# A change to a kernel

A Trainium2 kernel in Tile for eight cores. Each change is traced through the code before it is run; then its result is given, and at the end why.

## The inputs

From the reference program:

~~~python
kernel_name = 'mk_sandwich_d2_jaxref_r4_d745db'
~~~

The reference program's inputs, by name, type and shape, before any split over the cores:

~~~text
L0_attn_x: bfloat16 [4, 1024, 256]
L0_attn_wq: bfloat16 [256, 256]
L0_attn_bq: bfloat16 [256]
L0_attn_wk: bfloat16 [256, 256]
L0_attn_bk: bfloat16 [256]
L0_attn_wv: bfloat16 [256, 256]
L0_attn_bv: bfloat16 [256]
L0_attn_wo: bfloat16 [256, 256]
L0_attn_bo: bfloat16 [256]
L0_ffn_sg_w: bfloat16 [512, 256]
L0_ffn_su_w: bfloat16 [512, 256]
L0_ffn_sd_w: bfloat16 [256, 512]
L0_ffn_router_w: bfloat16 [8, 256]
L0_ffn_routing_bias: bfloat16 [8]
L0_ffn_wg: bfloat16 [8, 512, 256]
L0_ffn_wu: bfloat16 [8, 512, 256]
L0_ffn_wd: bfloat16 [8, 256, 512]
L1_attn_Wq: bfloat16 [256, 256]
L1_attn_bq: bfloat16 [256]
L1_attn_Wk: bfloat16 [256, 64]
L1_attn_bk: bfloat16 [64]
L1_attn_Wv: bfloat16 [256, 64]
L1_attn_bv: bfloat16 [64]
L1_attn_Wo: bfloat16 [256, 256]
L1_attn_bo: bfloat16 [256]
L1_ffn_gate_w: bfloat16 [8, 256]
L1_ffn_W1: bfloat16 [8, 384, 256]
L1_ffn_W2: bfloat16 [8, 256, 192]
L1_ffn_Ws1: bfloat16 [768, 256]
L1_ffn_Ws2: bfloat16 [256, 384]
~~~

## The kernel

This version passes the check below. Parts that the changes do not touch are left out, as marked.

~~~python
import concourse.bass as bass
import concourse.tile as tile
from concourse import mybir
from concourse.masks import make_identity
BF = mybir.dt.bfloat16
F32 = mybir.dt.float32
ALU = mybir.AluOpType
ACT = mybir.ActivationFunctionType
AX = mybir.AxisListType
RG = [list(range(8))]
SHIFT = 160.0
def input_shard_spec():
    r8 = ("core_a", "core_b", "hbm")
    r4 = ("core_a", "core_b")
    return {
        "L0_attn_x": (None, r8, None),
        "L0_ffn_wg": (r8, None, None),
        "L0_ffn_wu": (r8, None, None),
        "L0_ffn_wd": (r8, None, None),
        "L0_ffn_sg_w": (r4, "hbm"),
        "L0_ffn_su_w": (r4, "hbm"),
        "L0_ffn_sd_w": ("hbm", r4),
# ... lines 23 to 25 left out
def kernel(tc, ins, outs):
    nc = tc.nc
    out = outs[0]
    with tc.sbuf_pool(name="cst", bufs=1) as cst, tc.sbuf_pool(name="wk", bufs=2) as wk, tc.sbuf_pool(
        name="wk3", bufs=3
    ) as wk3, tc.psum_pool(name="psc", bufs=2) as psc, tc.psum_pool(name="pgen", bufs=2) as pgen, tc.psum_pool(
        name="pacc", bufs=1
    ) as pacc, tc.psum_pool(name="pav", bufs=1) as pav:
        def ct(shape, dt, name):
            return cst.tile(shape, dt, name=name)
        with tc.manual_schedule():
            emit(tc, nc, ins, out, cst, wk, wk3, psc, pgen, pacc, pav)
def emit(tc, nc, ins, out, cst, wk, wk3, psc, pgen, pacc, pav):
    def ct(shape, dt, name):
        return cst.tile(shape, dt, name=name)
    kp = "(k p) n -> p k n"
    DMA = nc.sync.dma_start
    x0 = ct([128, 4, 256], BF, "x0")
    wkv = ct([128, 2, 512], BF, "wkv")
    bkvr = ct([1, 512], BF, "bkvr")
    bqr = ct([1, 256], BF, "bqr")
    bor = ct([1, 256], BF, "bor")
# ... lines 48 to 58 left out
    sgu = ct([128, 3, 128], BF, "sgu")
    wg = ct([128, 4, 256], BF, "wg")
    wu = ct([128, 4, 256], BF, "wu")
    wd = ct([128, 2, 512], BF, "wd")
# ... lines 63 to 95 left out
    ident = ct([128, 128], BF, "ident")
    make_identity(nc, ident[:])
    ones = ct([1, 512], BF, "ones")
# ... lines 99 to 109 left out
    wo0f = ct([128, 2, 256], F32, "wo0f")
    wq1 = ct([128, 2, 4, 4, 32], BF, "wq1")
    wk1 = ct([128, 2, 4, 32], BF, "wk1")
    def gen(dt=F32, n=512):
        return pgen.tile([128, n], dt, name="gen")
    def sct():
        return psc.tile([128, 1024], F32, name="sc")
    def transp(dst, src, np_=128):
        nc.tensor.transpose(dst, src, ident[0:np_, 0:np_])
    def copy(act, o, s):
        if act:
            nc.scalar.copy(o, s)
        else:
            nc.vector.tensor_copy(o, s)
    def stats(src):
        st = wk3.tile([128, 6], F32, name="st")
        mv = wk3.tile([128, 2], F32, name="mv")
        ve = wk3.tile([128, 1], F32, name="ve")
        rs = wk3.tile([128, 1], F32, name="rs")
        nc.vector.bn_stats(st[:], src)
        nc.vector.bn_aggr(mv[:], st[:])
        nc.gpsimd.tensor_scalar(ve[:], mv[:, 1:2], 1e-5, 1.0, ALU.add, ALU.mult)
        nc.gpsimd.tensor_tensor(rs[:], ve[:], nhalf[:], ALU.pow)
        return mv, rs
    def ln_tile(dst, src, mv, rs):
        nc.vector.tensor_scalar(dst, src, mv[:, 0:1], rs[:], ALU.subtract, ALU.mult)
    def drain(g):
        for _ in g:
            pass
    def seq(*gs):
        for g in gs:
            yield from g
    def weave(main, side, ratio):
        acc = 0.0
        live = True
        for _ in main:
            acc += ratio
            while live and acc >= 1:
                acc -= 1
                live = next(side, "end") != "end"
            yield
        yield from side
    xT0 = ct([128, 2, 512], BF, "xT0")
    kvc = ct([128, 4, 2, 17], F32, "kvc")
    qT0 = ct([128, 2, 512], F32, "qT0")
    xn0 = [wk3.tile([128, 256], BF, name="xn") for _ in range(2)]
    ln0 = [stats(x0[:, b, :]) for b in range(3)]
    def l0_in(b):
        if b == 1:
            ln0.append(stats(x0[:, 3, :]))
        xn = wk3.tile([128, 256], BF, name="xn")
        ln_tile(xn[:], x0[:, b, :], *ln0[b])
        tp = gen(BF, 1024)
        for kk in range(2):
            transp(tp[:, kk * 128 : kk * 128 + 128], xn[:, kk * 128 : kk * 128 + 128])
        nc.scalar.copy(
            xT0[:, :, b * 128 : b * 128 + 128], tp[:, 0:256].rearrange("p (k t) -> p k t", k=2)
        )
    def l0_kv(b):
        ps = sct()
        for kk in range(2):
            nc.tensor.matmul(
                ps[:, 0:512], xT0[:, kk, b * 128 : b * 128 + 128], wkv[:, kk, :], start=kk == 0, stop=False
            )
        nc.tensor.matmul(ps[:, 0:512], ones[:, 0:128], bkvr[:], start=False, stop=True)
        kf = wk.tile([128, 256], BF, name="kf")
        vf = wk.tile([128, 2, 129], BF, name="vf")
        mn = wk.tile([128, 256], F32, name="mn")
        ex = wk.tile([128, 256], F32, name="ex")
        nc.gpsimd.memset(vf[:, :, 128:129], 1.0)
        nc.scalar.activation(mn[:], ps[:, 0:256], ACT.Relu, scale=-1.0)
        nc.scalar.activation(ex[:], mn[:], ACT.Exp, scale=-1.0)
        nc.scalar.copy(vf[:, :, 0:128], ps[:, 256:512].rearrange("p (j n) -> p j n", j=2))
        nc.vector.scalar_tensor_tensor(kf[:], ps[:, 0:256], 0.0, ex[:], ALU.max, ALU.add)
        return ps, kf, vf
    def l0_state(b, ps, kf, vf):
        for j in range(2):
            nc.tensor.matmul(
                ps[:, 512 + j * 129 : 641 + j * 129],
                kf[:, j * 128 : j * 128 + 128],
                vf[:, j, :],
                start=j == 0,
                stop=True,
                skip_group_check=True,
            )
        tm = wk.tile([128, 2, 8, 16], F32, name="tm")
        p3 = ps[:, 512:770].rearrange("p (j n) -> p j n", j=2)
        nc.vector.tensor_tensor(
            tm[:],
            p3[:, :, 0:128].rearrange("p j (h e) -> p j h e", e=16),
            mask[:].unsqueeze(1).unsqueeze(3).to_broadcast([128, 2, 8, 16]),
            ALU.mult,
        )
        nc.vector.reduce_sum(kvc[:, b, :, 0:16], tm[:].rearrange("p j h e -> p j e h"), axis=AX.X)
        nc.vector.tensor_copy(kvc[:, b, :, 16], p3[:, :, 128])
    def l0_q(j):
        ps = gen()
        js = slice(j * 128, j * 128 + 128)
        for kk in range(2):
            nc.tensor.matmul(ps[:], wq0[:, kk, js], xT0[:, kk, :], start=kk == 0, stop=False)
        nc.tensor.matmul(ps[:], bqr[:, js], ones[:], start=False, stop=True)
        mq = wk.tile([128, 512], F32, name="wb")
        eq = wk.tile([128, 512], F32, name="wb1")
        nc.scalar.activation(mq[:], ps[:], ACT.Relu, scale=-1.0)
        nc.scalar.activation(eq[:], mq[:], ACT.Exp, scale=-1.0)
        nc.vector.scalar_tensor_tensor(qT0[:, j, :], ps[:], 0.0, eq[:], ALU.max, ALU.add)
    l0_in(0)
    l0_in(1)
    held = None
    for b in range(4):
        cur = l0_kv(b)
        if b + 2 < 4:
            l0_in(b + 2)
        if held:
            l0_state(b - 1, *held)
        held = cur
    l0_state(3, *held)
    kva = ct([128, 8, 136], F32, "evl")
    with tc.collective(replica_groups=RG, shared_outs=[kva[:]], sems=1) as cc:
        (rsem,) = cc.sems
        inc = cc.remote_dma_broadcast_einops(
            kva[:], kvc[:].rearrange("p b j e -> p (b j e)"), remote_sem=rsem, repeat="R p f -> S p R f"
        )
        cc.wait_inc(rsem, inc, acquire=[kva[:]])
    mysh = ct([128, 384], BF, "mysh")
    evsh = ct([128, 8, 384], BF, "evsh")
    myw = [ct([128, 768], BF, "myw%d" % i) for i in range(4)]
    evw = [ct([128, 8, 768], BF, "evw%d" % i) for i in range(4)]
    myl = ct([128, 1280], BF, "myl")
    def gather(dst, src):
        with tc.collective(replica_groups=RG, shared_outs=[dst[:]], sems=1) as cc:
            (rsem,) = cc.sems
            inc = cc.remote_dma_broadcast_einops(dst[:], src[:], remote_sem=rsem, repeat="R p f -> S p R f")
            cc.wait_inc(rsem, inc, acquire=[dst[:]])
    def w0_share():
        ps = gen(BF, 1024)
        for a in range(3):
            transp(ps[:, a * 128 : a * 128 + 128], sgu[:, a, :])
        nc.scalar.copy(mysh[:, 0:128], ps[:, 0:128])
        nc.scalar.mul(mysh[:, 128:256], ps[:, 128:256], 0.5)
        nc.scalar.copy(mysh[:, 256:384], ps[:, 256:384])
    def w0_expert(i):
        ps = gen(BF, 1024)
        for kk in range(2):
            ks = slice(kk * 128, kk * 128 + 128)
            transp(ps[:, kk * 128 : kk * 128 + 128], wg[:, i, ks])
            transp(ps[:, 256 + kk * 128 : 384 + kk * 128], wu[:, i, ks])
            transp(ps[:, 512 + kk * 128 : 640 + kk * 128], wd[:, kk, i * 128 : i * 128 + 128])
        copy(i % 2 == 0, myw[i][:], ps[:, 0:768])
    l0_q(0)
    w0_share()
    l0_q(1)
    for i in range(4):
        w0_expert(i)
    with tc.collective(
        replica_groups=RG, shared_outs=[evsh[:]] + [e[:] for e in evw], sems=5
    ) as cc:
        incs = []
        for k, (d, s) in enumerate([(evsh, mysh)] + list(zip(evw, myw))):
# ... lines 269 to 275 left out
    rwT = ct([128, 2, 8], F32, "rwT")
    gwT = ct([128, 2, 8], F32, "gwT")
    ps = gen(BF, 1024)
    for kk in range(2):
        ks = slice(kk * 128, kk * 128 + 128)
        transp(ps[:, kk * 8 : kk * 8 + 8], rw[:, ks], 8)
        transp(ps[:, 16 + kk * 8 : 24 + kk * 8], gw[:, ks], 8)
    nc.scalar.copy(rwT[:].rearrange("p k e -> p (k e)"), ps[:, 0:16])
    nc.scalar.copy(gwT[:].rearrange("p k e -> p (k e)"), ps[:, 16:32])
    nc.scalar.copy(wo0f[:], wo0[:])
    xr = ct([128, 4, 256], F32, "xr")
    xT = ct([128, 2, 512], BF, "xT")
    def chain(b, src, xin, rT, lg_of, act):
        mv1, rs1 = stats(src)
        yield
        t = wk.tile([128, 256], F32, name="ct")
        nmr = wk.tile([128, 1], F32, name="nmr")
        nc.vector.scalar_tensor_tensor(t[:], src, rs1[:], xin, ALU.mult, ALU.add)
        nc.vector.scalar_tensor_tensor(nmr[:], mv1[:, 0:1], -1.0, rs1[:], ALU.mult, ALU.mult)
        mv2, rs2 = stats(t[:])
        nc.gpsimd.tensor_scalar(xr[:, b, :], t[:], 1.0, nmr[:], ALU.mult, ALU.add)
        yield
        bt = slice(b * 128, b * 128 + 128)
        if rT is None:
            xf = wk.tile([128, 256], BF, name="xfb")
            ln_tile(xf[:], t[:], mv2, rs2)
            yield
            ps = gen(BF, 1024)
            for kk in range(2):
                transp(ps[:, kk * 128 : kk * 128 + 128], xf[:, kk * 128 : kk * 128 + 128])
            copy(act, xT[:, :, bt], ps[:, 0:256].rearrange("p (k t) -> p k t", k=2))
            yield
            return
        xf = wk.tile([128, 256], F32, name="xf")
        ln_tile(xf[:], t[:], mv2, rs2)
        yield
        ps = gen()
        for kk in range(2):
            nc.tensor.transpose(ps[:, kk * 128 : kk * 128 + 128], xf[:, kk * 128 : kk * 128 + 128], identf[:])
        xTf = wk.tile([128, 2, 128], F32, name="tm")
        nc.vector.tensor_copy(xTf[:], ps[:, 0:256].rearrange("p (k t) -> p k t", k=2))
        nc.gpsimd.tensor_copy(xT[:, :, bt], xTf[:])
        yield
        ps = gen()
        for kk in range(2):
            nc.tensor.matmul(ps[:, 0:8], xTf[:, kk, :], rT[:, kk, :], start=kk == 0, stop=kk == 1)
        yield from lg_of(b, ps[:, 0:8])
    xw, wbs = {}, {}
    wts0 = [ct([128, 8], BF, "wts%d" % b) for b in range(4)]
    def bcast_w(dst, lhs, act):
        n = len(lhs)
        for q in range(0, n, 4):
            m = min(4, n - q)
            ps = gen()
            for k in range(m):
                nc.tensor.matmul(
                    ps[:, k * 128 : k * 128 + 128], lhs[q + k], ident[:], start=k == 0, stop=True, skip_group_check=True
                )
            copy(act, dst[:, q : q + m, :].rearrange("p e t -> p (e t)"), ps[:, 0 : m * 128])
            yield
    def small(n, dt=F32):
        return wk.tile([128, 8], dt, name=n)
    def route0(act):
        def f(b, lp):
            lg, th, pr, pm, m8 = small("lg"), small("th8"), small("pr"), small("pm"), small("m8")
            sm = wk.tile([128, 1], F32, name="sm")
            wts = wts0[b]
            nc.vector.tensor_tensor(lg[:], lp, rb[:], ALU.add)
            nc.scalar.activation(th[:], lg[:], ACT.Tanh, scale=0.5)
            nc.vector.max(m8[:], lg[:])
            yield
            nc.vector.tensor_scalar(pr[:], th[:], 1.0, None, ALU.add)
            nc.vector.scalar_tensor_tensor(pm[:], lg[:], m8[:, 1:2], pr[:], ALU.is_ge, ALU.mult)
            nc.vector.reduce_sum(sm[:], pm[:], axis=AX.X)
            nc.vector.reciprocal(sm[:], sm[:])
            nc.vector.tensor_scalar(wts[:], pm[:], sm[:], 0.5, ALU.mult, ALU.mult)
            yield
        return f
    def scale_x(b, act):
        wb = wk.tile([128, 8, 128], BF, name="wb")
        yield from bcast_w(wb, [wts0[b][:, e : e + 1].to_broadcast([128, 128]) for e in range(8)], act)
        xw[b] = wk.tile([128, 8, 2, 128], BF, name="xw")
        for e in range(8):
            nc.gpsimd.tensor_tensor(
                xw[b][:, e, :, :],
                xT[:, :, b * 128 : b * 128 + 128],
                wb[:, e : e + 1, :].to_broadcast([128, 2, 128]),
                ALU.mult,
            )
            if e % 2:
                yield
    def route1(act):
        def f(b, lp):
            lg, pr, pm, m8, nm = small("lg"), small("pr"), small("pm"), small("m8"), small("th8")
            sm = wk.tile([128, 1], F32, name="sm")
            wts = small("wts", BF)
            nc.vector.tensor_copy(lg[:], lp)
            nc.vector.max(m8[:], lg[:])
            nc.vector.tensor_scalar(nm[:], lg[:], m8[:, 0:1], None, ALU.subtract)
            nc.scalar.activation(pr[:], nm[:], ACT.Exp)
            yield
            nc.vector.reduce_sum(sm[:], pr[:], axis=AX.X)
            nc.vector.scalar_tensor_tensor(pm[:], lg[:], m8[:, 1:2], pr[:], ALU.is_ge, ALU.mult)
            nc.vector.reciprocal(sm[:], sm[:])
            nc.vector.tensor_scalar(wts[:], pm[:], sm[:], 0.5, ALU.mult, ALU.mult)
            wr = wk.tile([128, 8, 64], BF, name="wr")
            nc.gpsimd.tensor_copy(wr[:], wts[:].unsqueeze(2).to_broadcast([128, 8, 64]))
            yield
            lhs = []
            for p in range(4):
                for k in range(2):
                    lhs.append(wts[:, 2 * p + k : 2 * p + k + 1].to_broadcast([128, 128]))
                lhs.append(wr[:, 2 * p : 2 * p + 2, :].rearrange("p a c -> p (a c)"))
            wbs[b] = wk.tile([128, 12, 128], BF, name="wb1")
            yield from bcast_w(wbs[b], lhs, act)
        return f
    def ffn(units, silu, tiles, acc):
        n = len(units)
        hs = {}
        def gu(t):
            gl, ul, sc, _ = units[t]
            w = len(gl) * 128
            ps = tiles(t)
            first = True
            for side, lst in ((0, gl), (1, ul)):
                for s, (l0, l1, r0, r1) in enumerate(lst):
                    o = ps[:, side * w + s * 128 : side * w + s * 128 + 128]
                    nc.tensor.matmul(o, l0, r0, start=first, stop=False, skip_group_check=True)
                    nc.tensor.matmul(o, l1, r1, start=False, stop=True, skip_group_check=True)
                    first = False
            aa = wk3.tile([128, 256], BF, name="aa")
            hh = wk3.tile([128, 256], BF, name="hh")
            if silu:
                nc.scalar.activation(aa[:, 0:w], ps[:, 0:w], ACT.Silu)
            else:
                th = wk3.tile([128, 256], BF, name="th")
                nc.scalar.activation(th[:, 0:w], ps[:, 0:w], ACT.Tanh, scale=0.5)
                nc.vector.scalar_tensor_tensor(aa[:, 0:w], th[:, 0:w], 1.0, ps[:, 0:w], ALU.add, ALU.mult)
            if sc is not None:
                nc.gpsimd.tensor_tensor(aa[:, 0:w], aa[:, 0:w], sc, ALU.mult)
            if silu:
                nc.vector.scalar_tensor_tensor(hh[:, 0:w], aa[:, 0:w], 2.0, ps[:, w : 2 * w], ALU.mult, ALU.mult)
            else:
                nc.vector.tensor_tensor(hh[:, 0:w], aa[:, 0:w], ps[:, w : 2 * w], ALU.mult)
            hs[t] = hh
        def down(t):
            ds = units[t][3]
            hh = hs.pop(t)
            for s, d in enumerate(ds):
                nc.tensor.matmul(
                    acc[:],
                    hh[:, s * 128 : s * 128 + 128],
                    d,
                    start=(t == 0 and s == 0),
                    stop=(t == n - 1 and s == len(ds) - 1),
                    skip_group_check=True,
                )
        gu(0)
        yield
        for t in range(1, n):
            gu(t)
            if t >= 2:
                down(t - 2)
            yield
        down(n - 2)
        yield
        down(n - 1)
    def gen_tiles(t):
        return gen()
    def mix_tiles(t):
        return gen() if t % 2 else sct()
    accs = {}
    def ffn0(b, silu, tiles):
        bt = slice(b * 128, b * 128 + 128)
        x0r = (xT[:, 0, bt], xT[:, 1, bt])
        units = []
        for ip in range(2):
            g, u, d = [], [], []
            for i in (2 * ip, 2 * ip + 1):
                g.append((evsh[:, 2 * i, 0:128], evsh[:, 2 * i + 1, 0:128]) + x0r)
                u.append((evsh[:, 2 * i, 128:256], evsh[:, 2 * i + 1, 128:256]) + x0r)
                d.append(evsh[:, 2 * i : 2 * i + 2, 256:384])
            units.append((g, u, None, d))
        for ip in range(2):
            for e in range(8):
                xe = (xw[b][:, e, 0, :], xw[b][:, e, 1, :])
                g, u, d = [], [], []
                for i in (2 * ip, 2 * ip + 1):
                    W = evw[i]
                    g.append((W[:, e, 0:128], W[:, e, 128:256]) + x0r)
                    u.append((W[:, e, 256:384], W[:, e, 384:512]) + xe)
                    d.append(W[:, e, 512:768])
                units.append((g, u, None, d))
        accs[b] = pacc.tile([128, 256], F32, name="acc")
        yield from ffn(units, silu, tiles, accs[b])
    KV = ct([128, 8, 136], F32, "KV")
    def l0_out(b, act):
        kvs = wk.tile([128, 2, 17], F32, name="kvs")
# ... lines 474 to 489 left out
            ALU.mult,
        )
        yield
        ps = sct()
        for j in range(2):
            nc.tensor.matmul(
                ps[:, j * 136 : j * 136 + 136],
                qT0[:, j, b * 128 : b * 128 + 128],
# ... lines 498 to 503 left out
        zz = wk.tile([128, 2, 8], F32, name="zz")
        z = wk.tile([128, 2, 8], F32, name="z")
# ... lines 506 to 508 left out
        att = wk.tile([128, 256], F32, name="mn")
# ... lines 510 to 516 left out
        tp = gen()
        for j in range(2):
            nc.tensor.transpose(tp[:, j * 128 : j * 128 + 128], att[:, j * 128 : j * 128 + 128], identf[:])
        aT = wk.tile([128, 256], F32, name="ex")
        copy(act, aT[:], tp[:, 0:256])
        yield
        for j in range(2):
            nc.tensor.matmul(ps[:, 512:768], aT[:, j * 128 : j * 128 + 128], wo0f[:, j, :], start=j == 0, stop=False)
        nc.tensor.matmul(ps[:, 512:768], ones[:, 0:128], bor[:], start=False, stop=True)
        yield
        yield from chain(b, ps[:, 512:768], x0[:, b, :], rwT, route0(act), act)
    bq1T = ct([128, 4], F32, "bq1T")
    bk1T = ct([128, 1], F32, "bk1T")
    s4 = ct([128, 4, 256], F32, "s4")
    kve, q1 = {}, {}
    def att_setup():
        nc.gpsimd.memset(wq1[:], 0.0)
        nc.gpsimd.memset(wk1[:], 0.0)
        for kk in range(2):
            nc.gpsimd.tensor_copy(
                wq1[:, kk, :, :, 0:16], wq1r[:, kk, :].rearrange("p (h g d) -> p g h d", h=4, g=4)
            )
            nc.gpsimd.tensor_copy(wk1[:, kk, :, 0:16], wk1r[:, kk, :].rearrange("p (h d) -> p h d", h=4))
        ps = gen(BF, 1024)
        transp(ps[:, 0:4], brq[:].rearrange("g h d -> g (h d)"), 4)
        transp(ps[:, 4:5], brk[:].rearrange("g h d -> g (h d)"), 1)
        nc.vector.tensor_copy(bq1T[:], ps[:, 0:4])
        nc.vector.tensor_copy(bk1T[:], ps[:, 4:5])
        yield
    def att_pre(b):
        bt = slice(b * 128, b * 128 + 128)
        kvm = wk.tile([128, 196], BF, name="kvm")
        kve[b] = wk.tile([128, 8, 196], BF, name="kve")
        q1[b] = wk.tile([128, 4, 128], BF, name="q1")
        nc.gpsimd.memset(kvm[:, 128:196], 1.0)
        ps = gen()
        for kk in range(2):
# ... lines 554 to 556 left out
        for kk in range(2):
# ... lines 558 to 567 left out
        ps = gen()
# ... lines 569 to 586 left out
    def att(b):
        av = avs[b] = pav.tile([128, 512], F32, name="av")
        ees = {}
        def score(t):
            c, hp = t // 2, t % 2
            ps = sct()
            for s in range(2):
                h = hp * 2 + s
                hs = slice(32 * h, 32 * h + 32)
                nc.tensor.matmul(
                    ps[:, s * 512 : s * 512 + 512],
                    kve[b][hs, c, 0:128],
                    q1[b][hs, :, :].rearrange("p g t -> p (g t)"),
                    start=True,
                    stop=True,
                )
            ees[t] = wk3.tile([128, 2, 4, 128], BF, name="ee")
            nc.scalar.activation(ees[t][:].rearrange("p s g t -> p (s g t)"), ps[:], ACT.Exp, scale=0.25)
        def value(t):
            c, hp = t // 2, t % 2
            ee = ees.pop(t)
            for s in range(2):
                h = hp * 2 + s
                for g in range(4):
                    o = (g * 4 + h) * 17
                    nc.tensor.matmul(
                        av[:, o : o + 17],
                        ee[:, s, g, :],
                        kve[b][:, c, 128 + 17 * h : 145 + 17 * h],
                        start=(t == 0 and s == 0 and g == 0),
                        stop=(c == 7),
                        skip_group_check=True,
                    )
        score(0)
# ... lines 621 to 627 left out
        av = avs[b]
        a3 = av[:, 0:272].rearrange("p (n e) -> p n e", e=17)
        rc = wk.tile([128, 16], F32, name="rc")
        nc.vector.reciprocal(rc[:], a3[:, :, 16])
        at = ats[b] = wk.tile([128, 256], BF, name="att")
# ... lines 633 to 635 left out
            rc[:].unsqueeze(2).to_broadcast([128, 16, 16]),
            ALU.mult,
        )
    def att_post(b, act):
        at = ats[b]
        tp = gen(BF, 1024)
        for j in range(2):
            transp(tp[:, j * 128 : j * 128 + 128], at[:, j * 128 : j * 128 + 128])
        aT = wk.tile([128, 256], BF, name="aT")
        copy(act, aT[:], tp[:, 0:256])
        yield
        po = gen()
        for j in range(2):
            nc.tensor.matmul(po[:, 0:256], aT[:, j * 128 : j * 128 + 128], wo1[:, j, :], start=j == 0, stop=j == 1)
        nc.vector.tensor_tensor(s4[:, b, :], po[:, 0:256], bo1[:], ALU.add)
        yield
        yield from chain(b, s4[:, b, :], xr[:, b, :], gwT, route1(act), act)
    evl = ct([128, 8, 1280], BF, "evl")
    w1 = ct([128, 3, 256], BF, "wg")
    w2 = ct([128, 2, 256], BF, "wu")
    ws1 = ct([128, 6, 256], BF, "ws1")
    ws2 = ct([128, 2, 384], BF, "wd")
# ... lines 658 to 668 left out
    def l1_weights():
        ps = gen(BF, 1024)
        for kk in range(2):
            ks = slice(kk * 128, kk * 128 + 128)
            o = kk * 128
            transp(ps[:, o : o + 128], w1[:, 0, ks])
            tb = 512 + kk * 128
            transp(ps[:, tb : tb + 128], w1[:, 1, ks])
            transp(ps[:, 256 + o : 384 + o], w1[:, 2, ks])
        nc.scalar.copy(myl[:, 0:256], ps[:, 0:256])
        yt = ps[:, 512:768].rearrange("p (k c) -> p k c", k=2)
        y2 = ps[:, 256:512].rearrange("p (k c) -> p k c", k=2)
        d0 = myl[:, 256:512].rearrange("p (k c) -> p k c", k=2)
        nc.scalar.copy(myl[:, 512:640].rearrange("p (k c) -> p k c", k=2), yt[:, :, 0:64])
        nc.scalar.copy(d0[:, :, 0:64], yt[:, :, 64:128])
        nc.scalar.copy(d0[:, :, 64:128], y2[:, :, 0:64])
        nc.scalar.copy(myl[:, 640:768].rearrange("p (k c) -> p k c", k=2), y2[:, :, 64:128])
        yield
        ps = gen(BF, 1024)
        for hh in range(2):
            transp(ps[:, hh * 128 : hh * 128 + 128], w2[:, hh, 0:128])
            transp(ps[:, 256 + hh * 128 : 384 + hh * 128], w2[:, hh, 128:256])
        nc.scalar.copy(myl[:, 768:1280], ps[:, 0:512])
        gather(evl, myl)
        yield
        for kk in range(2):
            ks = slice(kk * 128, kk * 128 + 128)
            ps = gen(BF, 1024)
            for m in range(6):
                transp(ps[:, m * 128 : m * 128 + 128], ws1[:, m, ks])
            nc.scalar.mul(s1T[:, kk, 0:384], ps[:, 0:384], 0.5)
            nc.scalar.copy(s1T[:, kk, 384:768], ps[:, 384:768])
            yield
        ps = gen(BF, 1024)
        for hh in range(2):
            for m in range(3):
                transp(ps[:, m * 256 + hh * 128 : m * 256 + hh * 128 + 128], ws2[:, hh, m * 128 : m * 128 + 128])
        nc.scalar.copy(s2T[:].rearrange("p m d -> p (m d)"), ps[:, 0:768])
        yield
    def l1_tails():
        for p in range(4):
            nc.gpsimd.tensor_copy(w2t[0:64, p, :], evl[0:64, 2 * p, 1024:1280])
            nc.gpsimd.tensor_copy(w2t[64:128, p, :], evl[64:128, 2 * p + 1, 1024:1280])
            nc.gpsimd.tensor_copy(tails[:, p // 2, p % 2, :, :], evl[:, :, 512 + p * 64 : 576 + p * 64])
            yield
    def ffn1(b, silu, tiles):
        bt = slice(b * 128, b * 128 + 128)
        xr0 = (xT[:, 0, bt], xT[:, 1, bt])
        wb = wbs[b]
        subs = []
        for m in range(3):
            ms = slice(m * 128, m * 128 + 128)
            gs = slice(384 + m * 128, 512 + m * 128)
            subs.append(((s1T[:, 0, gs], s1T[:, 1, gs]) + xr0, (s1T[:, 0, ms], s1T[:, 1, ms]) + xr0, s2T[:, m, :]))
        for p in range(4):
            for t in range(2):
                e = 2 * p + t
                subs.append(
                    (
                        (evl[:, e, 256:384], evl[:, e, 384:512]) + xr0,
                        (evl[:, e, 0:128], evl[:, e, 128:256]) + xr0,
                        evl[:, e, 768:1024],
                    )
                )
            pr = slice(2 * p, 2 * p + 2)
            subs.append(
                (
                    tuple(tails[:, 1, kk, pr, :].rearrange("p a c -> p (a c)") for kk in range(2)) + xr0,
                    tuple(tails[:, 0, kk, pr, :].rearrange("p a c -> p (a c)") for kk in range(2)) + xr0,
                    w2t[:, p, :],
                )
            )
        parts = [(0, 2), (2, 3)] + [(k, k + 2) for k in range(3, 15, 2)]
        units = []
        for a, z in parts:
            sc = None if a < 3 else wb[:, a - 3 : z - 3, :].rearrange("p a t -> p (a t)")
            s = subs[a:z]
            units.append(([k[0] for k in s], [k[1] for k in s], sc, [k[2] for k in s]))
        accs[b] = pacc.tile([128, 256], F32, name="acc")
        yield from ffn(units, silu, tiles, accs[b])
    def out_post(b):
        acc = accs[b]
        mv, rs = stats(acc[:])
        yield
        ys = wk.tile([128, 256], F32, name="ct")
        ob = wk.tile([128, 256], BF, name="ob")
        oall = ct([128, 8, 256], BF, "KV")
        ln_tile(ys[:], acc[:], mv, rs)
        nc.vector.tensor_tensor(ob[:], ys[:], xr[:, b, :], ALU.add)
        gather(oall, ob)
        yield
        DMA(out=out[b, :, :].rearrange("(r p) f -> p r f", p=128), in_=oall[:])
    def post0(b, act):
        yield from chain(b, accs[b][:], xr[:, b, :], None, None, act)
        yield from att_pre(b)
    l1_loads()
    drain(seq(l0_out(0, True), scale_x(0, True)))
    drain(
        weave(
            ffn0(0, True, gen_tiles),
            seq(l0_out(1, True), scale_x(1, True), att_setup(), l0_out(2, True), l0_out(3, True)),
            2.5,
        )
    )
    drain(weave(ffn0(1, True, mix_tiles), seq(post0(0, True), scale_x(2, True), l1_weights()), 1.0))
    drain(weave(att(0), weave(ffn0(2, False, gen_tiles), seq(post0(1, False), scale_x(3, False), l1_tails()), 1.0), 1.2))
    drain(weave(att(1), weave(ffn0(3, False, gen_tiles), seq(post0(2, False), att_post(0, False)), 1.0), 1.2))
    drain(weave(att(2), seq(weave(ffn1(0, False, gen_tiles), seq(post0(3, False), att_post(1, False)), 2.0), out_post(0)), 1.0))
    drain(
        weave(
            att(3),
            seq(
                weave(ffn1(1, False, gen_tiles), att_post(2, False), 2.0),
                out_post(1),
                ffn1(2, False, gen_tiles),
            ),
            1.0,
        )
    )
    drain(seq(weave(att_post(3, True), out_post(2), 0.5), ffn1(3, True, mix_tiles), out_post(3)))
~~~

## The check

Each version is built for the chip and then run in the instruction-level simulator with its race detector on. The run must end, and the outputs must be finite and agree with the reference within bounds. A version can fail by a data race, a semaphore race, a deadlock, NaN or inf, wrong values, a read of memory that it has not written, or a refusal by the build. The simulator fills memory that was never written with NaN and refuses most reads of bytes that still belong to an earlier tile. Tile gives a tile its slot at its first write; tiles of one tag take their slots in the order in which the code first writes them, while other ready work may be reordered; a deadlock over slots is found when the kernel is built.

## Change 1, to the kernel above

~~~diff
--- before.py
+++ after.py
@@ -28,14 +28,14 @@
     out = outs[0]
     with tc.sbuf_pool(name="cst", bufs=1) as cst, tc.sbuf_pool(name="wk", bufs=2) as wk, tc.sbuf_pool(
         name="wk3", bufs=3
-    ) as wk3, tc.psum_pool(name="psc", bufs=2) as psc, tc.psum_pool(name="pgen", bufs=2) as pgen, tc.psum_pool(
+    ) as wk3, tc.sbuf_pool(name="wk8", bufs=7) as wk8, tc.psum_pool(name="psc", bufs=1) as psc, tc.psum_pool(name="pgen", bufs=2) as pgen, tc.psum_pool(
         name="pacc", bufs=1
     ) as pacc, tc.psum_pool(name="pav", bufs=1) as pav:
         def ct(shape, dt, name):
             return cst.tile(shape, dt, name=name)
         with tc.manual_schedule():
-            emit(tc, nc, ins, out, cst, wk, wk3, psc, pgen, pacc, pav)
-def emit(tc, nc, ins, out, cst, wk, wk3, psc, pgen, pacc, pav):
+            emit(tc, nc, ins, out, cst, wk, wk3, wk8, psc, pgen, pacc, pav)
+def emit(tc, nc, ins, out, cst, wk, wk3, wk8, psc, pgen, pacc, pav):
     def ct(shape, dt, name):
         return cst.tile(shape, dt, name=name)
     kp = "(k p) n -> p k n"
@@ -112,8 +112,10 @@
     wk1 = ct([128, 2, 4, 32], BF, "wk1")
     def gen(dt=F32, n=512):
         return pgen.tile([128, n], dt, name="gen")
-    def sct():
-        return psc.tile([128, 1024], F32, name="sc")
+    big = psc.tile([128, 4, 512], F32, name="sc")
+    def hop(n):
+        for _ in range(n):
+            yield
     def transp(dst, src, np_=128):
         nc.tensor.transpose(dst, src, ident[0:np_, 0:np_])
     def copy(act, o, s):
@@ -122,10 +124,10 @@
         else:
             nc.vector.tensor_copy(o, s)
     def stats(src):
-        st = wk3.tile([128, 6], F32, name="st")
-        mv = wk3.tile([128, 2], F32, name="mv")
-        ve = wk3.tile([128, 1], F32, name="ve")
-        rs = wk3.tile([128, 1], F32, name="rs")
+        st = wk8.tile([128, 6], F32, name="st")
+        mv = wk8.tile([128, 2], F32, name="mv")
+        ve = wk8.tile([128, 1], F32, name="ve")
+        rs = wk8.tile([128, 1], F32, name="rs")
         nc.vector.bn_stats(st[:], src)
         nc.vector.bn_aggr(mv[:], st[:])
         nc.gpsimd.tensor_scalar(ve[:], mv[:, 1:2], 1e-5, 1.0, ALU.add, ALU.mult)
@@ -139,61 +141,70 @@
     def seq(*gs):
         for g in gs:
             yield from g
-    def weave(main, side, ratio):
-        acc = 0.0
-        live = True
+    def par(main, *sides):
+        acc = [0.0] * len(sides)
+        live = [True] * len(sides)
         for _ in main:
-            acc += ratio
-            while live and acc >= 1:
-                acc -= 1
-                live = next(side, "end") != "end"
-            yield
-        yield from side
+            for k, (g, rate) in enumerate(sides):
+                acc[k] += rate
+                while live[k] and acc[k] >= 1:
+                    acc[k] -= 1
+                    live[k] = next(g, "end") != "end"
+            yield
+        gs = [g for (g, _), l in zip(sides, live) if l]
+        while gs:
+            gs = [g for g in gs if next(g, "end") != "end"]
+            yield
+    warm = gen()
+    for k in range(30):
+        nc.tensor.matmul(warm[:, 0:128], ident[:], ident[:], start=True, stop=True)
     xT0 = ct([128, 2, 512], BF, "xT0")
     kvc = ct([128, 4, 2, 17], F32, "kvc")
     qT0 = ct([128, 2, 512], F32, "qT0")
-    xn0 = [wk3.tile([128, 256], BF, name="xn") for _ in range(2)]
-    ln0 = [stats(x0[:, b, :]) for b in range(3)]
+    ln0 = [stats(x0[:, b, :]) for b in range(4)]
     def l0_in(b):
-        if b == 1:
-            ln0.append(stats(x0[:, 3, :]))
         xn = wk3.tile([128, 256], BF, name="xn")
         ln_tile(xn[:], x0[:, b, :], *ln0[b])
         tp = gen(BF, 1024)
         for kk in range(2):
             transp(tp[:, kk * 128 : kk * 128 + 128], xn[:, kk * 128 : kk * 128 + 128])
-        nc.scalar.copy(
-            xT0[:, :, b * 128 : b * 128 + 128], tp[:, 0:256].rearrange("p (k t) -> p k t", k=2)
-        )
-    def l0_kv(b):
-        ps = sct()
-        for kk in range(2):
-            nc.tensor.matmul(
-                ps[:, 0:512], xT0[:, kk, b * 128 : b * 128 + 128], wkv[:, kk, :], start=kk == 0, stop=False
-            )
-        nc.tensor.matmul(ps[:, 0:512], ones[:, 0:128], bkvr[:], start=False, stop=True)
-        kf = wk.tile([128, 256], BF, name="kf")
-        vf = wk.tile([128, 2, 129], BF, name="vf")
-        mn = wk.tile([128, 256], F32, name="mn")
-        ex = wk.tile([128, 256], F32, name="ex")
-        nc.gpsimd.memset(vf[:, :, 128:129], 1.0)
-        nc.scalar.activation(mn[:], ps[:, 0:256], ACT.Relu, scale=-1.0)
+        copy(
+            b % 2,
+            xT0[:, :, b * 128 : b * 128 + 128],
+            tp[:, 0:256].rearrange("p (k t) -> p k t", k=2),
+        )
+    def l0_kv(p):
+        for i in range(2):
+            b = 2 * p + i
+            for kk in range(2):
+                nc.tensor.matmul(
+                    big[:, b, :], xT0[:, kk, b * 128 : b * 128 + 128], wkv[:, kk, :], start=kk == 0, stop=False
+                )
+            nc.tensor.matmul(big[:, b, :], ones[:, 0:128], bkvr[:], start=False, stop=True)
+        bs = slice(2 * p, 2 * p + 2)
+        kf = wk.tile([128, 2, 256], BF, name="kf")
+        vf = wk.tile([128, 2, 2, 129], BF, name="vf")
+        mn = wk.tile([128, 2, 256], F32, name="wb")
+        ex = wk.tile([128, 2, 256], F32, name="wb1")
+        nc.gpsimd.memset(vf[:, :, :, 128:129], 1.0)
+        nc.scalar.activation(mn[:], big[:, bs, 0:256], ACT.Relu, scale=-1.0)
         nc.scalar.activation(ex[:], mn[:], ACT.Exp, scale=-1.0)
-        nc.scalar.copy(vf[:, :, 0:128], ps[:, 256:512].rearrange("p (j n) -> p j n", j=2))
-        nc.vector.scalar_tensor_tensor(kf[:], ps[:, 0:256], 0.0, ex[:], ALU.max, ALU.add)
-        return ps, kf, vf
-    def l0_state(b, ps, kf, vf):
+        nc.scalar.copy(vf[:, :, :, 0:128], big[:, bs, 256:512].rearrange("p b (j n) -> p b j n", j=2))
+        nc.vector.scalar_tensor_tensor(kf[:], big[:, bs, 0:256], 0.0, ex[:], ALU.max, ALU.add)
+        return kf, vf
+    def l0_state(b, kf, vf):
+        ps = gen()
         for j in range(2):
             nc.tensor.matmul(
-                ps[:, 512 + j * 129 : 641 + j * 129],
-                kf[:, j * 128 : j * 128 + 128],
-                vf[:, j, :],
+                ps[:, j * 129 : j * 129 + 129],
+                kf[:, b % 2, j * 128 : j * 128 + 128],
+                vf[:, b % 2, j, :],
                 start=j == 0,
                 stop=True,
                 skip_group_check=True,
             )
         tm = wk.tile([128, 2, 8, 16], F32, name="tm")
-        p3 = ps[:, 512:770].rearrange("p (j n) -> p j n", j=2)
+        p3 = ps[:, 0:258].rearrange("p (j n) -> p j n", j=2)
         nc.vector.tensor_tensor(
             tm[:],
             p3[:, :, 0:128].rearrange("p j (h e) -> p j h e", e=16),
@@ -202,6 +213,25 @@
         )
         nc.vector.reduce_sum(kvc[:, b, :, 0:16], tm[:].rearrange("p j h e -> p j e h"), axis=AX.X)
         nc.vector.tensor_copy(kvc[:, b, :, 16], p3[:, :, 128])
+    mysh = ct([128, 384], BF, "mysh")
+    evsh = ct([128, 8, 384], BF, "evsh")
+    myw = [ct([128, 768], BF, "myw%d" % i) for i in range(4)]
+    evw = [ct([128, 8, 768], BF, "evw%d" % i) for i in range(4)]
+    myl = ct([128, 1280], BF, "myl")
+    def w0_share():
+        ps = pacc.tile([128, 1024], BF, name="acc")
+        for k, a in enumerate((0, 2, 1)):
+            transp(ps[:, k * 128 : k * 128 + 128], sgu[:, a, :])
+        nc.scalar.copy(mysh[:, 0:256], ps[:, 0:256])
+        nc.scalar.mul(mysh[:, 256:384], ps[:, 256:384], 0.5)
+    def w0_expert(i):
+        ps = (pav if i % 2 == 0 else pacc).tile([128, 1024], BF, name="av" if i % 2 == 0 else "acc")
+        for kk in range(2):
+            ks = slice(kk * 128, kk * 128 + 128)
+            transp(ps[:, kk * 128 : kk * 128 + 128], wg[:, i, ks])
+            transp(ps[:, 256 + kk * 128 : 384 + kk * 128], wu[:, i, ks])
+            transp(ps[:, 512 + kk * 128 : 640 + kk * 128], wd[:, kk, i * 128 : i * 128 + 128])
+        copy(i % 2 == 0, myw[i][:], ps[:, 0:768])
     def l0_q(j):
         ps = gen()
         js = slice(j * 128, j * 128 + 128)
@@ -215,15 +245,16 @@
         nc.vector.scalar_tensor_tensor(qT0[:, j, :], ps[:], 0.0, eq[:], ALU.max, ALU.add)
     l0_in(0)
     l0_in(1)
-    held = None
-    for b in range(4):
-        cur = l0_kv(b)
-        if b + 2 < 4:
-            l0_in(b + 2)
-        if held:
-            l0_state(b - 1, *held)
-        held = cur
-    l0_state(3, *held)
+    l0_in(2)
+    l0_in(3)
+    kv0 = l0_kv(0)
+    kv1 = l0_kv(1)
+    w0_share()
+    l0_state(0, *kv0)
+    l0_state(1, *kv0)
+    w0_expert(0)
+    l0_state(2, *kv1)
+    l0_state(3, *kv1)
     kva = ct([128, 8, 136], F32, "evl")
     with tc.collective(replica_groups=RG, shared_outs=[kva[:]], sems=1) as cc:
         (rsem,) = cc.sems
@@ -231,36 +262,16 @@
             kva[:], kvc[:].rearrange("p b j e -> p (b j e)"), remote_sem=rsem, repeat="R p f -> S p R f"
         )
         cc.wait_inc(rsem, inc, acquire=[kva[:]])
-    mysh = ct([128, 384], BF, "mysh")
-    evsh = ct([128, 8, 384], BF, "evsh")
-    myw = [ct([128, 768], BF, "myw%d" % i) for i in range(4)]
-    evw = [ct([128, 8, 768], BF, "evw%d" % i) for i in range(4)]
-    myl = ct([128, 1280], BF, "myl")
     def gather(dst, src):
         with tc.collective(replica_groups=RG, shared_outs=[dst[:]], sems=1) as cc:
             (rsem,) = cc.sems
             inc = cc.remote_dma_broadcast_einops(dst[:], src[:], remote_sem=rsem, repeat="R p f -> S p R f")
             cc.wait_inc(rsem, inc, acquire=[dst[:]])
-    def w0_share():
-        ps = gen(BF, 1024)
-        for a in range(3):
-            transp(ps[:, a * 128 : a * 128 + 128], sgu[:, a, :])
-        nc.scalar.copy(mysh[:, 0:128], ps[:, 0:128])
-        nc.scalar.mul(mysh[:, 128:256], ps[:, 128:256], 0.5)
-        nc.scalar.copy(mysh[:, 256:384], ps[:, 256:384])
-    def w0_expert(i):
-        ps = gen(BF, 1024)
-        for kk in range(2):
-            ks = slice(kk * 128, kk * 128 + 128)
-            transp(ps[:, kk * 128 : kk * 128 + 128], wg[:, i, ks])
-            transp(ps[:, 256 + kk * 128 : 384 + kk * 128], wu[:, i, ks])
-            transp(ps[:, 512 + kk * 128 : 640 + kk * 128], wd[:, kk, i * 128 : i * 128 + 128])
-        copy(i % 2 == 0, myw[i][:], ps[:, 0:768])
     l0_q(0)
-    w0_share()
+    w0_expert(1)
     l0_q(1)
-    for i in range(4):
-        w0_expert(i)
+    w0_expert(2)
+    w0_expert(3)
     with tc.collective(
         replica_groups=RG, shared_outs=[evsh[:]] + [e[:] for e in evw], sems=5
     ) as cc:
@@ -285,37 +296,37 @@
     nc.scalar.copy(wo0f[:], wo0[:])
     xr = ct([128, 4, 256], F32, "xr")
     xT = ct([128, 2, 512], BF, "xT")
-    def chain(b, src, xin, rT, lg_of, act):
+    def chain(b, src, xin, rT, lg_of, act, lag):
         mv1, rs1 = stats(src)
-        yield
+        yield from hop(lag)
         t = wk.tile([128, 256], F32, name="ct")
         nmr = wk.tile([128, 1], F32, name="nmr")
         nc.vector.scalar_tensor_tensor(t[:], src, rs1[:], xin, ALU.mult, ALU.add)
         nc.vector.scalar_tensor_tensor(nmr[:], mv1[:, 0:1], -1.0, rs1[:], ALU.mult, ALU.mult)
         mv2, rs2 = stats(t[:])
         nc.gpsimd.tensor_scalar(xr[:, b, :], t[:], 1.0, nmr[:], ALU.mult, ALU.add)
-        yield
+        yield from hop(lag)
         bt = slice(b * 128, b * 128 + 128)
         if rT is None:
             xf = wk.tile([128, 256], BF, name="xfb")
             ln_tile(xf[:], t[:], mv2, rs2)
-            yield
+            yield from hop(lag)
             ps = gen(BF, 1024)
             for kk in range(2):
                 transp(ps[:, kk * 128 : kk * 128 + 128], xf[:, kk * 128 : kk * 128 + 128])
             copy(act, xT[:, :, bt], ps[:, 0:256].rearrange("p (k t) -> p k t", k=2))
-            yield
+            yield from hop(lag)
             return
         xf = wk.tile([128, 256], F32, name="xf")
         ln_tile(xf[:], t[:], mv2, rs2)
-        yield
+        yield from hop(lag)
         ps = gen()
         for kk in range(2):
             nc.tensor.transpose(ps[:, kk * 128 : kk * 128 + 128], xf[:, kk * 128 : kk * 128 + 128], identf[:])
         xTf = wk.tile([128, 2, 128], F32, name="tm")
         nc.vector.tensor_copy(xTf[:], ps[:, 0:256].rearrange("p (k t) -> p k t", k=2))
         nc.gpsimd.tensor_copy(xT[:, :, bt], xTf[:])
-        yield
+        yield from hop(lag)
         ps = gen()
         for kk in range(2):
             nc.tensor.matmul(ps[:, 0:8], xTf[:, kk, :], rT[:, kk, :], start=kk == 0, stop=kk == 1)
@@ -335,7 +346,7 @@
             yield
     def small(n, dt=F32):
         return wk.tile([128, 8], dt, name=n)
-    def route0(act):
+    def route0(act, lag=1):
         def f(b, lp):
             lg, th, pr, pm, m8 = small("lg"), small("th8"), small("pr"), small("pm"), small("m8")
             sm = wk.tile([128, 1], F32, name="sm")
@@ -343,7 +354,7 @@
             nc.vector.tensor_tensor(lg[:], lp, rb[:], ALU.add)
             nc.scalar.activation(th[:], lg[:], ACT.Tanh, scale=0.5)
             nc.vector.max(m8[:], lg[:])
-            yield
+            yield from hop(lag)
             nc.vector.tensor_scalar(pr[:], th[:], 1.0, None, ALU.add)
             nc.vector.scalar_tensor_tensor(pm[:], lg[:], m8[:, 1:2], pr[:], ALU.is_ge, ALU.mult)
             nc.vector.reduce_sum(sm[:], pm[:], axis=AX.X)
@@ -364,7 +375,7 @@
             )
             if e % 2:
                 yield
-    def route1(act):
+    def route1(act, lag):
         def f(b, lp):
             lg, pr, pm, m8, nm = small("lg"), small("pr"), small("pm"), small("m8"), small("th8")
             sm = wk.tile([128, 1], F32, name="sm")
@@ -373,14 +384,14 @@
             nc.vector.max(m8[:], lg[:])
             nc.vector.tensor_scalar(nm[:], lg[:], m8[:, 0:1], None, ALU.subtract)
             nc.scalar.activation(pr[:], nm[:], ACT.Exp)
-            yield
+            yield from hop(lag)
             nc.vector.reduce_sum(sm[:], pr[:], axis=AX.X)
             nc.vector.scalar_tensor_tensor(pm[:], lg[:], m8[:, 1:2], pr[:], ALU.is_ge, ALU.mult)
             nc.vector.reciprocal(sm[:], sm[:])
             nc.vector.tensor_scalar(wts[:], pm[:], sm[:], 0.5, ALU.mult, ALU.mult)
             wr = wk.tile([128, 8, 64], BF, name="wr")
             nc.gpsimd.tensor_copy(wr[:], wts[:].unsqueeze(2).to_broadcast([128, 8, 64]))
-            yield
+            yield from hop(lag)
             lhs = []
             for p in range(4):
                 for k in range(2):
@@ -404,7 +415,7 @@
                     nc.tensor.matmul(o, l1, r1, start=False, stop=True, skip_group_check=True)
                     first = False
             aa = wk3.tile([128, 256], BF, name="aa")
-            hh = wk3.tile([128, 256], BF, name="hh")
+            hh = wk8.tile([128, 256], BF, name="hh")
             if silu:
                 nc.scalar.activation(aa[:, 0:w], ps[:, 0:w], ACT.Silu)
             else:
@@ -430,20 +441,23 @@
                     stop=(t == n - 1 and s == len(ds) - 1),
                     skip_group_check=True,
                 )
-        gu(0)
-        yield
-        for t in range(1, n):
+        done = 0
+        for t in range(n):
             gu(t)
-            if t >= 2:
-                down(t - 2)
-            yield
-        down(n - 2)
-        yield
-        down(n - 1)
+            if t >= min(5, n - 2):
+                for _ in range(2):
+                    if done < t - 1:
+                        down(done)
+                        done += 1
+            yield
+        while done < n:
+            down(done)
+            done += 1
+            yield
     def gen_tiles(t):
         return gen()
     def mix_tiles(t):
-        return gen() if t % 2 else sct()
+        return big[:, t // 2 % 4, :] if t % 2 else gen()
     accs = {}
     def ffn0(b, silu, tiles):
         bt = slice(b * 128, b * 128 + 128)
@@ -453,8 +467,8 @@
             g, u, d = [], [], []
             for i in (2 * ip, 2 * ip + 1):
                 g.append((evsh[:, 2 * i, 0:128], evsh[:, 2 * i + 1, 0:128]) + x0r)
-                u.append((evsh[:, 2 * i, 128:256], evsh[:, 2 * i + 1, 128:256]) + x0r)
-                d.append(evsh[:, 2 * i : 2 * i + 2, 256:384])
+                u.append((evsh[:, 2 * i, 256:384], evsh[:, 2 * i + 1, 256:384]) + x0r)
+                d.append(evsh[:, 2 * i : 2 * i + 2, 128:256])
             units.append((g, u, None, d))
         for ip in range(2):
             for e in range(8):
@@ -490,7 +504,7 @@
             ALU.mult,
         )
         yield
-        ps = sct()
+        ps = big[:, b, :]
         for j in range(2):
             nc.tensor.matmul(
                 ps[:, j * 136 : j * 136 + 136],
@@ -521,10 +535,10 @@
         copy(act, aT[:], tp[:, 0:256])
         yield
         for j in range(2):
-            nc.tensor.matmul(ps[:, 512:768], aT[:, j * 128 : j * 128 + 128], wo0f[:, j, :], start=j == 0, stop=False)
-        nc.tensor.matmul(ps[:, 512:768], ones[:, 0:128], bor[:], start=False, stop=True)
-        yield
-        yield from chain(b, ps[:, 512:768], x0[:, b, :], rwT, route0(act), act)
+            nc.tensor.matmul(ps[:, 0:256], aT[:, j * 128 : j * 128 + 128], wo0f[:, j, :], start=j == 0, stop=False)
+        nc.tensor.matmul(ps[:, 0:256], ones[:, 0:128], bor[:], start=False, stop=True)
+        yield
+        yield from chain(b, ps[:, 0:256], x0[:, b, :], rwT, route0(act), act, 1)
     bq1T = ct([128, 4], F32, "bq1T")
     bk1T = ct([128, 1], F32, "bk1T")
     s4 = ct([128, 4, 256], F32, "s4")
@@ -543,7 +557,7 @@
         nc.vector.tensor_copy(bq1T[:], ps[:, 0:4])
         nc.vector.tensor_copy(bk1T[:], ps[:, 4:5])
         yield
-    def att_pre(b):
+    def att_pre(b, lag):
         bt = slice(b * 128, b * 128 + 128)
         kvm = wk.tile([128, 196], BF, name="kvm")
         kve[b] = wk.tile([128, 8, 196], BF, name="kve")
@@ -589,31 +603,30 @@
         ees = {}
         def score(t):
             c, hp = t // 2, t % 2
-            ps = sct()
-            for s in range(2):
-                h = hp * 2 + s
+            ps = big[:, :, hp * 256 : hp * 256 + 256]
+            for h in range(4):
                 hs = slice(32 * h, 32 * h + 32)
                 nc.tensor.matmul(
-                    ps[:, s * 512 : s * 512 + 512],
+                    ps[:, h, :],
                     kve[b][hs, c, 0:128],
-                    q1[b][hs, :, :].rearrange("p g t -> p (g t)"),
+                    q1[b][hs, 2 * hp : 2 * hp + 2, :].rearrange("p g t -> p (g t)"),
                     start=True,
                     stop=True,
+                    skip_group_check=True,
                 )
-            ees[t] = wk3.tile([128, 2, 4, 128], BF, name="ee")
-            nc.scalar.activation(ees[t][:].rearrange("p s g t -> p (s g t)"), ps[:], ACT.Exp, scale=0.25)
+            ees[t] = wk3.tile([128, 4, 2, 128], BF, name="ee")
+            nc.scalar.activation(ees[t][:].rearrange("p h g t -> p h (g t)"), ps, ACT.Exp, scale=0.25)
         def value(t):
             c, hp = t // 2, t % 2
             ee = ees.pop(t)
-            for s in range(2):
-                h = hp * 2 + s
-                for g in range(4):
-                    o = (g * 4 + h) * 17
+            for h in range(4):
+                for gi in range(2):
+                    o = ((2 * hp + gi) * 4 + h) * 17
                     nc.tensor.matmul(
                         av[:, o : o + 17],
-                        ee[:, s, g, :],
+                        ee[:, h, gi, :],
                         kve[b][:, c, 128 + 17 * h : 145 + 17 * h],
-                        start=(t == 0 and s == 0 and g == 0),
+                        start=(t == 0 and h == 0 and gi == 0),
                         stop=(c == 7),
                         skip_group_check=True,
                     )
@@ -636,20 +649,21 @@
             rc[:].unsqueeze(2).to_broadcast([128, 16, 16]),
             ALU.mult,
         )
-    def att_post(b, act):
+    def att_post(b, act, lag):
+        yield from hop(lag)
         at = ats[b]
         tp = gen(BF, 1024)
         for j in range(2):
             transp(tp[:, j * 128 : j * 128 + 128], at[:, j * 128 : j * 128 + 128])
         aT = wk.tile([128, 256], BF, name="aT")
         copy(act, aT[:], tp[:, 0:256])
-        yield
+        yield from hop(lag)
         po = gen()
         for j in range(2):
             nc.tensor.matmul(po[:, 0:256], aT[:, j * 128 : j * 128 + 128], wo1[:, j, :], start=j == 0, stop=j == 1)
         nc.vector.tensor_tensor(s4[:, b, :], po[:, 0:256], bo1[:], ALU.add)
         yield
-        yield from chain(b, s4[:, b, :], xr[:, b, :], gwT, route1(act), act)
+        yield from chain(b, s4[:, b, :], xr[:, b, :], gwT, route1(act, lag), act, lag)
     evl = ct([128, 8, 1280], BF, "evl")
     w1 = ct([128, 3, 256], BF, "wg")
     w2 = ct([128, 2, 256], BF, "wu")
@@ -758,31 +772,39 @@
         gather(oall, ob)
         yield
         DMA(out=out[b, :, :].rearrange("(r p) f -> p r f", p=128), in_=oall[:])
-    def post0(b, act):
-        yield from chain(b, accs[b][:], xr[:, b, :], None, None, act)
-        yield from att_pre(b)
+    def post0(b, act, lag):
+        yield from hop(lag - 1)
+        yield from chain(b, accs[b][:], xr[:, b, :], None, None, act, lag)
+        yield from att_pre(b, lag)
     l1_loads()
-    drain(seq(l0_out(0, True), scale_x(0, True)))
+    drain(par(l0_out(0, True), (l0_out(1, True), 1)))
+    drain(scale_x(0, True))
     drain(
-        weave(
+        par(
             ffn0(0, True, gen_tiles),
-            seq(l0_out(1, True), scale_x(1, True), att_setup(), l0_out(2, True), l0_out(3, True)),
-            2.5,
+            (seq(par(l0_out(2, True), (l0_out(3, True), 1)), att_setup(), scale_x(1, True)), 1),
         )
     )
-    drain(weave(ffn0(1, True, mix_tiles), seq(post0(0, True), scale_x(2, True), l1_weights()), 1.0))
-    drain(weave(att(0), weave(ffn0(2, False, gen_tiles), seq(post0(1, False), scale_x(3, False), l1_tails()), 1.0), 1.2))
-    drain(weave(att(1), weave(ffn0(3, False, gen_tiles), seq(post0(2, False), att_post(0, False)), 1.0), 1.2))
-    drain(weave(att(2), seq(weave(ffn1(0, False, gen_tiles), seq(post0(3, False), att_post(1, False)), 2.0), out_post(0)), 1.0))
+    drain(par(ffn0(1, True, mix_tiles), (post0(0, True, 1), 1), (scale_x(2, True), 0.5), (l1_weights(), 0.4)))
     drain(
-        weave(
-            att(3),
-            seq(
-                weave(ffn1(1, False, gen_tiles), att_post(2, False), 2.0),
-                out_post(1),
-                ffn1(2, False, gen_tiles),
-            ),
-            1.0,
+        par(
+            att(0),
+            (ffn0(2, False, gen_tiles), 1.2),
+            (post0(1, False, 2), 1),
+            (scale_x(3, False), 0.5),
+            (l1_tails(), 0.25),
         )
     )
-    drain(seq(weave(att_post(3, True), out_post(2), 0.5), ffn1(3, True, mix_tiles), out_post(3)))
+    drain(par(att(1), (ffn0(3, False, gen_tiles), 1.2), (post0(2, False, 2), 1), (att_post(0, False, 2), 1.3)))
+    drain(
+        par(
+            att(2),
+            (post0(3, False, 2), 1),
+            (att_post(1, False, 2), 1.3),
+            (seq(ffn1(0, False, gen_tiles), out_post(0)), 0.7),
+        )
+    )
+    drain(par(att(3), (att_post(2, False, 2), 1.3), (seq(ffn1(1, False, gen_tiles), out_post(1)), 0.7)))
+    drain(par(att_post(3, True, 1), (ffn1(2, False, gen_tiles), 0.7)))
+    drain(par(ffn1(3, True, mix_tiles), (out_post(2), 0.5)))
+    drain(out_post(3))
~~~

### Trace

1. The diff, in order.
   - Pools: adds `wk8` (7 slots). `psc` goes to one slot holding `big` [128,4,512] F32, and `stats` and `hh` move to `wk8`.
   - `weave` becomes `par`, and `hop` is new. A `warm` tile takes 30 matmuls.
   - `l0_in` runs four times up front. `l0_kv` works on pairs of `big` banks under tags `wb`/`wb1`, and `l0_state` writes a `gen` bank.
   - `w0_share`/`w0_expert` use the `acc` and `av` slots, and the column order of `mysh` is swapped.
   - `chain`, `route0`, `route1`, `att_post` and `post0` gain lags.
   - `ffn` delays `down`, and `mix_tiles` uses `big` banks.
   - `l0_out` works in bank b. `score`/`value` are re-laid over four banks. The final stages are re-woven.

2. PSUM space. `big` is 4*512*4 = 8192 B per partition, four banks. `pgen` has 2, `pacc` 1 and `pav` 1, which makes eight. `[128, 1024]` BF is 2048 B, one bank, so the borrowed `acc`/`av` slots keep their size.

3. SBUF growth. `hh` goes from 3 to 7 slots of 512 B (+2048). `kf` gains 512 and `vf` 516 per slot, over two slots. The stats tiles add about half a KiB. That is near 5 KiB in all. The full total cannot be formed, because several tile declarations are left out; the printed tiles do not show an overrun.

4. `warm` reads `ident`, which `make_identity` wrote earlier. Nothing reads `warm`, and its `gen` slot is free once its matmuls end.

5. Does the front part hold too many tiles? Four `stats` calls keep four `mv`/`rs` pairs, within 7. Each `xn` and `tp` is consumed inside its own `l0_in`. `kf` and `vf` are allocated twice, for `kv0` and `kv1`, with two slots each. `mn`/`ex` at [128,2,256] F32 are 2 KiB and share `wb`/`wb1` with the 2 KiB `mq`/`eq`; they are finished inside `l0_kv`.

6. `l0_kv(p)`: for p=1, b is 2 and 3, writing banks 2 and 3 with a start at kk=0 in each. `big[:, bs, 0:256]` is [128,2,256], matching `mn`, and the vector instruction has one PSUM input. `l0_state(3, *kv1)` takes `kf[:, 1, ...]`, correct for b=3. Its second matmul has `start=False` in a bank whose bits the first one cleared. By the Trainium skill's PSUM page, `first_mm` clears the whole bank and a later matmul overwrites where the bit is clear, so columns 129:258 come out fresh.

7. `mysh` now holds sgu 0 in 0:128, sgu 2 in 128:256 and half of sgu 1 in 256:384. `ffn0` reads up from 256:384 and down from 128:256. Earlier, up was sgu 1 with the 0.5 and down was sgu 2. The same values meet the same roles.

8. `l0_out(b)` in bank b. The q matmuls write columns 0:272, and the output projection now writes 0:256 of that bank instead of a second bank. Does it overwrite numerators still needed? The projection reads `aT`, which descends from `att`, which needs those numerators, so the data chain orders it. Lines 498 to 516 are partly left out, but no printed line reads the old numerators afterwards. Interleaved pairs use distinct banks, and the two-slot tags serve one tile per chain.

9. `hh` count for n=18. After `gu(5)`, units 0..5 are live: six. Then `down(0)` and `down(1)` run; `gu(6)` makes five live, then two more go. At t=7, 4..7 are live. From t=8 one goes per trip. The last trip, t=17, leaves 16 and 17 for the closing loop. The peak is six of seven. For n=8 the threshold is also 5. Downs stay in order, so start and stop fall on the first and last.

10. `acc` has one slot: does the next `down(0)` precede the last read of the old one?
    - `ffn0(1)` with `post0(0, True, 1)`: stats at trip 1, `t` at trip 2, first `down` at trip 6.
    - `att(0)` with `ffn0(2)` at 1.2: `gu(0)`..`gu(3)` in trips 1 to 4, and `gu(5)` with `down(0)` at trip 5 at the earliest. `post0(1, False, 2)` yields once, runs stats at trip 2, and reads `src` for `t` at trip 4. The margin is one trip and it closes. `att(1)` has the same rates.
    - `att(2)`: `ffn1(0)` at 0.7 reaches its sixth step at trip 9, while `post0(3)` reads at trip 4.
    - `ffn1(3)` with `out_post(2)` at 0.5: stats at trip 2, `ln_tile` at trip 4, `down(0)` at trip 6.
    - The others follow a drained `out_post`.

11. `xw`, `wbs`, `kve`, `q1`: two slots each. `xw[2]` is written beside `ffn0(1)`, after `ffn0(0)` has drained; `xw[3]` beside `ffn0(2)`, after `ffn0(1)`. `wbs[2]` comes beside `ffn1(1)`, after `ffn1(0)`; `wbs[3]` beside `ffn1(2)`, after `ffn1(1)`. `kve[2]` comes in the `att(1)` stage, after `att(0)`. Producers are drained one stage before their consumers. `att_pre` is partly left out, and its signature is the only shown change.

12. Attention. Row tile h reads partitions 32h:32h+32. The PSUM page warns that different row tiles may not write one bank at once, and queue order does not separate them. `ps[:, h, :]` is bank h, columns hp*256 onward. So h=0..3 land in four different banks, and the next score puts the same row tile into the same bank's other half. The question closes on `big[:, :, hp * 256 : hp * 256 + 256]`.

13. Does `start=True` for hp=1 damage the hp=0 half still awaiting Exp? It clears bits, not data, and no score accumulates. ScalarE reading one half while TensorE writes the other would collide, but the shared tile makes Tile order same-bank accesses of two engines.

14. `value`: g = 2*hp+gi and o = (g*4+h)*17; `ee[:, h, gi, :]` matches the q1 slice `2*hp : 2*hp+2`. The start falls once, at t=0, h=0, gi=0, and other columns first overwrite. At c=7, all 16 column groups of 17 have been accumulated. The body of `att` after `score(0)` is partly left out and unaltered by the diff.

15. `mix_tiles`: odd t uses bank t//2%4 and even t uses `gen`. During `ffn0(1)` and `ffn1(3)` no attention runs. Each `gu` writes and reads its bank before the next user, four odd units later, and tile tracking orders reuse. Stats slots: two lagged chains hold four at most, plus one for `out_post`. `ct` serves two chains, and `out_post` takes one only after both have read theirs.

16. Collectives keep one trace order on every core, and evl's gather ends in the stage before `l1_tails`. No fault was followed to a failure. The riskiest access is the four-row-tile score write, closed by one bank per h. Next is the one-trip margin of `acc`, closed by the trip-4 read. Unseen SBUF space leaves some doubt; the forecast is that the version passes.

Verdict before the run: it passes the check (chance of passing: 80 in 100).

### Result

The version passed the check.

## Why change 1 passed

A near version deadlocked:

~~~text
concourse.bass_interp.DeadlockException: Deadlock detected!
Tile mv_251 (needed by I-255, InstBNStatsAggregate from kernel.py::132) is waiting for a slot of tag 'mv' (without tag= or offset=, a tile's tag is its name) of pool 'wk3' (bufs=3); all of that tag's slots are held by mv_227, mv_235, mv_243.
Tile wg_446 (needed by I-454, InstDMACopy from kernel.py::677) is waiting for a slot of tag 'wg' (without tag= or offset=, a tile's tag is its name) of pool 'cst' (bufs=1); all of that tag's slots are held by wg_138.
If the tiles on a line above must be live at the same time, raise bufs= for their tag or give some of them another tag.
[cut]
~~~

From that version to this one:

~~~diff
--- before.py
+++ after.py
@@ -125,8 +125,8 @@
             nc.vector.tensor_copy(o, s)
     def stats(src):
-        st = wk3.tile([128, 6], F32, name="st")
-        mv = wk3.tile([128, 2], F32, name="mv")
-        ve = wk3.tile([128, 1], F32, name="ve")
-        rs = wk3.tile([128, 1], F32, name="rs")
+        st = wk8.tile([128, 6], F32, name="st")
+        mv = wk8.tile([128, 2], F32, name="mv")
+        ve = wk8.tile([128, 1], F32, name="ve")
+        rs = wk8.tile([128, 1], F32, name="rs")
         nc.vector.bn_stats(st[:], src)
         nc.vector.bn_aggr(mv[:], st[:])
@@ -691,5 +691,5 @@
             transp(ps[:, 256 + o : 384 + o], w1[:, 2, ks])
         nc.scalar.copy(myl[:, 0:256], ps[:, 0:256])
-        yt = ps[:, 0:256].rearrange("p (k c) -> p k c", k=2)
+        yt = ps[:, 512:768].rearrange("p (k c) -> p k c", k=2)
         y2 = ps[:, 256:512].rearrange("p (k c) -> p k c", k=2)
         d0 = myl[:, 256:512].rearrange("p (k c) -> p k c", k=2)
~~~

The easiest place to break is the start of layer 0. `ln0 = [stats(x0[:, b, :]) for b in range(4)]` now writes four `mv`/`rs` pairs before the first `ln_tile` reads any. Each pair is held until `ln_tile(xn[:], x0[:, b, :], *ln0[b])` in its own `l0_in`, so four slots are needed at once. The change takes them from `wk8` with `bufs=7`: `mv = wk8.tile([128, 2], F32, name="mv")`.

The near version took the stats tiles from `wk3`, with `bufs=3`. Its message matches: `mv_251`, needed by `InstBNStatsAggregate`, waits while `mv_227`, `mv_235` and `mv_243` hold every slot. The three `ln_tile` reads that would free them come later in the code, behind the waiting instruction. The `wg_446` line is likely a consequence: `wg_138` is freed only after the `w0_expert` transposes, which also come later.

The earlier passing kernel kept `wk3` safe by making three stats first and the fourth inside `l0_in(1)`, after `ln_tile` of block 0 was written. The rule, from the message and the stated slot behaviour: tiles of one tag that must be live together cannot outnumber its slots.

On a chip. No chip run of this version is shown, and a pass in the simulator leaves that open.

The trace in hindsight. The forecast was right. Step 5 decided it: four `mv`/`rs` pairs against seven slots, recounted and correct. Steps 9 and 10 also recount: six `hh` of seven at t=5; the `acc` read at trip 4 precedes `down(0)` at trip 5 or later.

Two steps have false words. Step 10 says "The others follow a drained `out_post`", which does not hold for `ffn0(0)`: the `acc` slot before it held the tile of `w0_expert(3)`, whose `copy` reads it earlier in the code, so the conclusion stands. Step 16 says "evl's gather ends in the stage before `l1_tails`". It is only issued there: `cc.wait_inc` executes nothing, and the `l1_tails` reads of `evl` wait for the count through `acquire=[dst[:]]`.

Steps 3, 8, 11 and 14 rested partly on left-out lines. The pass settles the SBUF space left open in step 3 and, for this check, the unseen lines of `l0_out`, `att_pre` and `att`.

To carry over. When a change computes statistics for more blocks before their first use, count the tiles of each tag live until the last read of the first one, and compare that count with the pool's `bufs`.
